# A change to a kernel

A Trainium2 kernel in raw Bass. Each change is traced through the code before it is run; then its result is given, and at the end why.

## The inputs

From the reference program:

~~~python
kernel_name = 'mk_cond_seq_d2_seqx_r4_2eda0f'
~~~

The reference program's inputs, by name, type and shape:

~~~text
x: float32 [128, 64, 256]
itok_B_0_2: int32 [128]
itok_B_0_15: int32 [128]
L0_cond_w1_nr: float32 [256, 256]
L0_cond_b1_nr: float32 [256]
L0_cond_w2_nr: float32 [256, 256]
L0_cond_b2_nr: float32 [256]
L0_cond_w1_tsr: float32 [256, 256]
L0_cond_b1_tsr: float32 [256]
L0_cond_w2_tsr: float32 [256, 256]
L0_cond_b2_tsr: float32 [256]
L0_cond_w1_sr: float32 [256, 512]
L0_cond_b1_sr: float32 [512]
L0_cond_w2_sr: float32 [512, 256]
L0_cond_b2_sr: float32 [256]
L0_cond_w3_sr: float32 [256, 256]
L0_cond_b3_sr: float32 [256]
L0_cond_gamma: float32 [256]
L0_cond_beta: float32 [256]
L1_cond_down_W: float32 [64, 256]
L1_cond_down_b: float32 [64]
L1_cond_up_W: float32 [256, 64]
L1_cond_up_b: float32 [256]
L1_cond_expert_W: float32 [16, 64, 64]
L1_cond_expert_b: float32 [16, 64]
L1_cond_domain_emb: float32 [16, 64]
L1_cond_ln_gamma: float32 [256]
L1_cond_ln_beta: float32 [256]
~~~

## The kernel

This version passes the check below. Parts that the changes do not touch are left out, as marked.

~~~python
from contextlib import ExitStack
import concourse.bass as bass
from concourse import mybir
F32 = mybir.dt.float32
F32R = mybir.dt.float32r
I32 = mybir.dt.int32
ALU = mybir.AluOpType
ACT = mybir.ActivationFunctionType
AX = mybir.AxisListType
P = 128
EPS = 1e-5
SR, NR, TSR, OTHER = range(4)
KINDS = 4
COL_B2_SR, COL_B1_NR, COL_B1_TSR, COL_B1_SR, COL_G1, COL_BETA1, COL_DOWN_B, COLS = 0, 2, 4, 6, 10, 12, 14, 15
def conditioned_layers(nc, x_feat, cond_dom, w1_sr, w2_sr, w1_two, last_w, last_b, per_feature, per_unit, out):
    B, _, KC, T = x_feat.shape
    H = KC * P
    A = per_unit.shape[0] - 1
    E = (per_unit.shape[1] - H) // (2 + 2 * A)
    TE = E + 2
    G = 4
    N = G * T
    TT = N // P
    S_MIN = B // G
    S_MAX = S_MIN + KINDS - 1
    POS = (S_MAX + 1) * G
    WIDTH = POS + 6 * G
    assert B == P and 2 * T == P and 2 * A == P and TT == 2 and KC == 2
    assert out.shape[0] == B + KINDS * (G - 1)
    with ExitStack() as ctx:
        def sb(name, shape, dt=F32):
            return ctx.enter_context(nc.sbuf_tensor(name, shape, dt))
        def ps(name, shape):
            return ctx.enter_context(nc.psum_tensor(name, shape, F32))
        def sem(name):
            return ctx.enter_context(nc.semaphore(name))
        W_DRAM = {"w1_sr": w1_sr, "w1_two": w1_two, "w2_sr": w2_sr, "last": last_w}
        W_COLS = {name: w.shape[1] for name, w in W_DRAM.items()}
        LW = KC * H
        W = {n: sb(n + "_sb", [P, c]) for n, c in W_COLS.items()}
        WH = {n: sb(n + "_hi", [P, c + LW * (n == "last")], F32R) for n, c in W_COLS.items()}
        WL = {n: sb(n + "_lo", [P, c + LW * (n == "last")], F32R) for n, c in W_COLS.items()}
        FEAT = sb("per_feature_sb", [P, COLS + KC * 2 * A + 2 * H])
        COL = FEAT[:, 0:COLS]
        DD = FEAT[:, COLS:COLS + KC * 2 * A].rearrange("p (c m) -> p c m", c=KC)
        G2 = FEAT[:, COLS + KC * 2 * A:].rearrange("p (v n) -> p v n", v=2)
        UNIT = sb("per_unit_sb", [A + 1, H + 2 * E + TE * 2 * A])
        UPB = UNIT[:, 0:H]
        EB = UNIT[0:A, H:H + E]
        EM = UNIT[0:A, H + E:H + 2 * E]
        EXP = UNIT[0:A, H + 2 * E:].rearrange("p (e m) -> p e m", e=TE)
        LB = sb("last_b_sb", [KINDS, H])
        LB_HI = sb("last_b_hi4", [KINDS, H], F32R)
        LB_LO = sb("last_b_lo4", [KINDS, H], F32R)
        LBH = sb("last_b_hi", [P, KINDS * H], F32R)
        IDI = sb("ids_i", [P, 2], I32)
        ident = sb("ident", [P, P])
        before = sb("before", [P, P])
        ones = sb("ones", [P, P])
        ones2 = sb("ones2", [P, P], F32R)
        seq_no = sb("seq_no", [P, 1])
        pos_no = sb("pos_no", [P, POS])
        sc = sb("sort_scratch", [P, 40])
        kind1 = sb("kind_onehot", [P, KINDS])
        start = sb("kind_start", [P, KINDS + 1])
        nslot_i = sb("kind_slots_i", [P, KINDS], I32)
        nslot_s = sb("kind_slots_s", [P, KINDS], I32)
        table_at = sb("table_at", [P, 1])
        kind_no = sb("kind_no", [P, 1])
        place = sb("place", [P, POS])
        below = sb("below", [P, POS])
        pad = sb("pad_scratch", [1, 4, POS])
        MOVES = sb("moves", [1, POS // G + 6, 2 * G], I32)
        IDS = sb("ids", [1, 2, WIDTH], I32)
        BND = sb("bounds", [1, KINDS], I32)
        BE = sb("expert_const", [A + 1, TE])
        CH = sb("const_hi", [TE, H], F32R)
        CL = sb("const_lo", [TE, H], F32R)
        T1 = sb("table_hi", [P, TE * H], F32R)
        T2 = sb("table_lo", [A + 2, TE * H], F32R)
        mhalf = sb("minus_half", [P, 2 * TT])
        XF = [sb(f"x{p}", [P, KC, G, T]) for p in range(2)]
        XH = [sb(f"x_hi{p}", [P, KC, G, T], F32R) for p in range(2)]
        XL = [sb(f"x_lo{p}", [P, KC, G, T], F32R) for p in range(2)]
        h1 = sb("h1", [P, 2 * KC, N])
        h1h = sb("h1_hi", [P, 2 * KC, N], F32R)
        h1l = sb("h1_lo", [P, 2 * KC, N], F32R)
        h2 = sb("h2", [P, KC, N])
        h2h = sb("h2_hi", [P, KC, N], F32R)
        h2l = sb("h2_lo", [P, KC, N], F32R)
        ZN = sb("zn", [P, TT, H])
        YT = [sb(f"yt{p}", [P, KC, N]) for p in range(2)]
        GF = [sb(f"gelu_f{p}", [P, N]) for p in range(2)]
        S = [sb(f"stack{p}", [P, TT, 3, T], F32R) for p in range(2)]
        X2 = [sb(f"stack_hi{p}", [A + 2, TT, 3, T], F32R) for p in range(2)]
        N2 = [sb(f"n{p}", [P, TT, H]) for p in range(2)]
        O = [sb(f"o{p}", [P, TT, H]) for p in range(2)]
        ST = [[sb(f"st{n}{p}", [P, TT, 6]) for p in range(2)] for n in range(2)]
        MV = [[sb(f"mv{n}{p}", [P, TT, 2]) for p in range(2)] for n in range(2)]
        VE = [sb(f"ve{p}", [P, 2, TT]) for p in range(2)]
        RS = [sb(f"rs{p}", [P, 2, TT]) for p in range(2)]
        NM = [sb(f"nm{p}", [P, TT]) for p in range(2)]
        H0 = ps("ps_h0", [P, 2, N])
        H1 = ps("ps_h1", [P, 2, N])
        ZP = [ps(f"ps_z{p}", [P, TT, H]) for p in range(2)]
        TP = ps("ps_t", [P, KC, N])
        DP = ps("ps_d", [P, 2 * N])
        UP = [ps(f"ps_u{p}", [P, TT, H]) for p in range(2)]
# ... lines 109 to 125 left out
        s_store_ids = sem("s_store_ids")
        s_lb_zero = sem("s_lb_zero")
        s_pad = sem("s_pad")
        s_const_ps = sem("s_const_ps")
        s_ct = sem("s_ct")
# ... lines 131 to 138 left out
        ld_x = [sem(f"ld_x{p}") for p in range(2)]
        st_out = [sem(f"st_out{p}") for p in range(2)]
        stored = sem("stored")
        x_hi = sem("x_hi")
        x_lo = sem("x_lo")
        x_used = sem("x_used")
# ... lines 145 to 149 left out
        h2_hi = sem("h2_hi")
        h0_full = sem("h0_full")
        h1_full = sem("h1_full")
        h2_full = sem("h2_full")
# ... lines 154 to 163 left out
        zn_act = sem("zn_act")
        t_ps = sem("t_ps")
        yt_act = sem("yt_act")
# ... lines 167 to 172 left out
        HEAD, MAIN, LATE, DRAIN = "head", "main", "late", "drain"
        HEAD_STEPS = 4
        TAIL_START = S_MIN - S_MIN % 2 - 2
        LAST_STEP = S_MAX + 4
        EARLY_PAIRS = 3
        PAIRS_IN_STEP = {-1: (3, 4), 0: (5, 6), 1: (7, 8)}
        assert TE == 2 * 9
        def steps(eng, n_slots, last_lag):
            for g in range(-1, HEAD_STEPS):
                yield g, g // 2, g % 2, HEAD
            with eng.Fori(HEAD_STEPS // 2, TAIL_START // 2) as i:
                for p in range(2):
                    yield 2 * i + p, i, p, MAIN
            with eng.Fori(TAIL_START // 2, (LAST_STEP + 1) // 2) as i:
                for p in range(2):
                    with eng.If(2 * i + p < n_slots):
                        yield 2 * i + p, i, p, LATE
                    with eng.Else():
                        with eng.If(2 * i + p < n_slots + last_lag):
                            yield 2 * i + p, i, p, DRAIN
        def pairs(where, g):
            return PAIRS_IN_STEP.get(g, ()) if where == HEAD else ()
        def table_bank(j):
            return DP[:, :].rearrange("p (e n) -> p e n", e=2) if j == 2 else UP[j % 2][:, :, :]
        def on_slot(eng, g, lag, where, n_slots):
            if (where == LATE and lag < 0) or (where == DRAIN and lag > 0):
                with eng.If(g < n_slots + lag):
                    yield g - lag
            elif where in (MAIN, LATE) or (where == HEAD and g >= lag):
                yield g - lag
        def bounds(eng):
            eng.wait_ge(s_load_ids, 1)
            _, v = nc.values_load_multi_w_load_instructions(
                BND[0:1, 0:KINDS], engines=[eng.engine], min_val=0, max_val=S_MAX,
                skip_runtime_bounds_check_because="sums of counts that add up to the number of sequences")
            return v
        def values(eng, ap, top):
            _, v = nc.values_load_multi_w_load_instructions(
                ap, engines=[eng.engine], min_val=0, max_val=top,
                skip_runtime_bounds_check_because="the entries are worked out from one-hot sums")
            return v
        flat_moves = MOVES[:, :, :].rearrange("a s m -> a (s m)")
        def kind_of(eng, slot):
            return values(eng, IDS[0:1, 1, bass.ds(slot * G, 1)], OTHER)[0]
        def pair_cols(tile):
            return tile[:, :, 0:3:2, :]
        def flat(ap):
            return ap.rearrange("p a n -> p (a n)")
        def load_sequence(eng, row, p, k):
            src = x_feat[bass.ds(row, 1), :, :, :].rearrange("a p c t -> (a p) c t")
            eng.dma_start(XF[p][:, :, k, :], src).then_inc(ld_x[p], 16)
        block = ctx.enter_context(nc.Block())
        @block.sync
        def _(sp):
            sp.dma_start(IDI[:, :], cond_dom).then_inc(s_ids_in, 16)
            for name in ("w1_sr", "w1_two"):
                sp.dma_start(W[name][:, :], W_DRAM[name]).then_inc(s_w_in[name], 16)
            def load(ids, p):
                for k in range(G):
                    load_sequence(sp, ids[k], p, k)
            def rows_to_load(slot):
                return values(sp, flat_moves[:, bass.ds(slot * 2 * G, G)], B - 1)
            def rows_to_store(slot):
                return values(sp, flat_moves[:, bass.ds((slot + 5) * 2 * G + G, G)], out.shape[0] - 1)
            sp.wait_ge(s_load_ids, 1)
            rows = values(sp, flat_moves[:, 0:G // 2], B - 1)
            for k in range(G // 2):
                load_sequence(sp, rows[k], 0, k)
            load(rows_to_load(1), 1)
            n_slots = bounds(sp)[OTHER]
            sp.wait_ge(s_lb, 1)
            sp.wait_ge(s_lbh_zero, 1)
            for row, half in enumerate((LB_HI, LB_LO)):
                sp.dma_start(LBH[row:row + 1, :].bitcast(F32), half[:, :].bitcast(F32)).then_inc(s_lb_low, 16)
            sp.wait_ge(s_ct, 1)
            sp.dma_start(T2[A:A + 1, :].bitcast(F32), CH[:, :].bitcast(F32)).then_inc(s_ct_in, 16)
            sp.dma_start(T2[A + 1:A + 2, :].bitcast(F32), CL[:, :].bitcast(F32)).then_inc(s_ct_in, 16)
            sp.wait_ge(s_store_ids, 1)
            for g, i, p, where in steps(sp, n_slots, 4):
                q = 1 - p
                if where == HEAD and g < 0:
                    continue
                if where == MAIN:
                    rows = values(sp, flat_moves[:, bass.ds((g + 2) * 2 * G, 2 * G)], out.shape[0] - 1)
                    to_load = [nc.s_assert_within(row, 0, B - 1, skip_runtime_bounds_check_because="an input's row")
                               for row in rows[0:G]]
                    to_store = rows[G:2 * G]
                for slot in on_slot(sp, g, -2, where, n_slots):
                    rows = to_load if where == MAIN else rows_to_load(slot)
                    sp.wait_ge(x_used, g + 1)
                    load(rows, p)
                for slot in on_slot(sp, g, 3, where, n_slots):
                    rows = to_store if where == MAIN else rows_to_store(slot)
                    sp.wait_ge(o_made, slot + 1)
                    for k in range(G):
                        sp.dma_start(out[bass.ds(rows[k], 1), :, :].rearrange("a t n -> (a t) n"),
                                     O[q][T * (k % 2):T * (k % 2) + T, k // 2, :]).then_inc(st_out[q], 16)
                if where in (LATE, DRAIN):
                    for slot in on_slot(sp, g, 4, where, n_slots):
                        sp.wait_ge(st_out[p], 16 * G * (i - 1))
                        sp.sem_inc(stored, 1)
        @block.gpsimd
        def _(pool):
            pool.memset(ones[:, :], 1.0)
            pool.memset(ident[:, :], 0.0).then_inc(s_const, 1)
            pool.iota(seq_no[:, :], pattern=[[0, 1]], base=0, channel_multiplier=1,
                      allow_small_or_imprecise_dtypes=True)
            pool.iota(pos_no[:, :], pattern=[[1, POS]], base=0, channel_multiplier=0,
                      allow_small_or_imprecise_dtypes=True).then_inc(s_const, 1)
            pool.wait_ge(s_const, 2)
            pool.affine_select(out=before[:, :], in_=ones[:, :], compare_op=ALU.is_gt, fill=0.0, base=0,
                               pattern=[[1, P]], channel_multiplier=-1)
            pool.affine_select(out=ident[:, :], in_=ident[:, :], compare_op=ALU.not_equal, fill=1.0, base=0,
                               pattern=[[-1, P]], channel_multiplier=1)
            pool.memset(mhalf[:, :], -0.5).then_inc(s_const, 1)
            for p in range(2):
                pool.memset(VE[p][:, :, :], 1.0).then_inc(s_ve_ones, 1)
            pool.wait_ge(s_placed, 2)
            for half in (WH["last"], WL["last"]):
                ins = pool.memset(half[:, OTHER * LW:].bitcast(F32), 0.0)
            ins.then_inc(s_zero_last, 1)
            pool.memset(LBH[:, :].bitcast(F32), 0.0).then_inc(s_lbh_zero, 1)
            b_sr, _, _, n_slots = bounds(pool)
            def low(dst, full, high, made, ready, g):
                pool.wait_ge(made, g + 1)
                pool.tensor_tensor(dst, full, high.bitcast(F32), ALU.subtract).then_inc(ready, 1)
            def power(g, p, where):
                for slot in on_slot(pool, g, 0, where, n_slots):
                    pool.wait_ge(var[0], slot + 1)
                for slot in on_slot(pool, g, 3, where, n_slots):
                    pool.wait_ge(var[1], slot + 1)
                    if where == DRAIN:
                        power_of_step(p)
                if where != DRAIN:
                    power_of_step(p)
            def power_of_step(p):
                pool.tensor_tensor(RS[p][:, :, :], VE[p][:, :, :], mhalf[:, :].rearrange("p (n t) -> p n t", n=2),
                                   ALU.pow).then_inc(rstd, 1)
            pool.wait_ge(s_ve_ones, 2)
            for g, i, p, where in steps(pool, n_slots, 3):
                q = 1 - p
                if where == HEAD and g < 0:
                    continue
                if where == DRAIN:
                    power(g, p, where)
                    continue
                with pool.If(g < b_sr):
                    for slot in on_slot(pool, g, 0, where, n_slots):
                        low(h1l[:, 0:2, :], h1[:, 0:2, :], h1h[:, 0:2, :], h0_full, h0_lo, g)
                        low(h1l[:, 2:4, :], h1[:, 2:4, :], h1h[:, 2:4, :], h1_full, h1_lo, g)
                        low(h2l[:, :, :], h2[:, :, :], h2h[:, :, :], h2_full, h2_lo, g)
                with pool.Else():
                    for slot in on_slot(pool, g, 0, where, n_slots):
                        low(h2l[:, 0, :], h2[:, 0, :], h2h[:, 0, :], h0_full, h0_lo, g)
                        low(h2l[:, 1, :], h2[:, 1, :], h2h[:, 1, :], h1_full, h1_lo, g)
                power(g, p, where)
        @block.vector
        def _(dve):
            done = [0]
            def step(ins):
                done[0] += 1
                ins.then_inc(s_prep, 1)
                dve.wait_ge(s_prep, done[0])
            C, D, LO, HI = sc[:, 0:1], sc[:, 1:2], sc[:, 2:3], sc[:, 3:4]
# ... lines 337 to 380 left out
            dve.tensor_copy(MOVES[:, 0:POS // G, 0:G],
                            ZP[0][0:1, 0, 0:POS].rearrange(by_slot, k=G)).then_inc(s_load_ids, 1)
            def weight_low(name):
                cut = slice(0, W_COLS[name])
                dve.wait_ge(s_wh[name], 1)
                dve.tensor_tensor(WL[name][:, cut], W[name][:, :], WH[name][:, cut].bitcast(F32),
                                  ALU.subtract).then_inc(s_wl[name], 1)
            weight_low("w1_sr")
            dve.wait_ge(s_ids_ps, 2)
            dve.tensor_copy(IDS[:, 1, 0:POS], ZP[1][0:1, 0, 0:POS])
            dve.tensor_scalar(pad[:, 0, :], H1[0:1, 1, 0:POS], -1.0, float(B), ALU.mult, ALU.add).then_inc(s_pad, 1)
            dve.tensor_copy(IDS[:, 0, 0:POS], H0[0:1, 1, 0:POS]).then_inc(s_ids, 1)
            dve.wait_ge(s_unit_in, 16)
            dve.tensor_tensor(BE[0:A, 0:E], EB, EM, ALU.add)
# ... lines 395 to 401 left out
            def table_low(j):
                bank = table_bank(j)
                at = slice(2 * H * j, 2 * H * (j + 1))
                dve.wait_ge(s_fold_hi, j + 1)
                dve.tensor_tensor(T2[0:A, at], flat(bank[0:A]), T1[0:A, at].bitcast(F32),
                                  ALU.subtract).then_inc(s_fold_lo, 1)
            n_slots = bounds(dve)[OTHER]
            def input_low(slot, p):
                dve.wait_ge(x_hi, slot + 1)
                dve.tensor_tensor(XL[p][:, :, :, :], XF[p][:, :, :, :], XH[p][:, :, :, :].bitcast(F32),
                                  ALU.subtract).then_inc(x_lo, 1)
            input_low(0, 0)
            weight_low("w2_sr")
            dve.wait_ge(s_pad, 1)
            step(dve.tensor_tensor(pad[:, 1, :], pad[:, 0, :], pos_no[0:1, :], ALU.add))
            step(dve.tensor_tensor(pad[:, 2, :], ZP[1][0:1, 1, 0:POS], pad[:, 1, :], ALU.mult))
            step(dve.tensor_tensor(pad[:, 3, :], pad[:, 1, :], pad[:, 2, :], ALU.subtract))
            dve.tensor_tensor(MOVES[:, 5:5 + POS // G, G:2 * G], ZP[0][0:1, 0, 0:POS].rearrange(by_slot, k=G),
                              pad[:, 3, :].rearrange(by_slot, k=G), ALU.add).then_inc(s_store_ids, 1)
            for j in range(EARLY_PAIRS):
                table_low(j)
            dve.wait_ge(s_lb_in, 16)
            step(dve.tensor_copy(LB_HI[:, :], LB[:, :]))
            dve.tensor_tensor(LB_LO[:, :], LB[:, :], LB_HI[:, :].bitcast(F32), ALU.subtract).then_inc(s_lb, 1)
            weight_low("last")
            dve.wait_ge(s_const_ps, 1)
            step(dve.tensor_copy(CH[:, :], TP[0:TE, 0, :]))
            dve.tensor_tensor(CL[:, :], TP[0:TE, 0, :], CH[:, :].bitcast(F32), ALU.subtract).then_inc(s_ct, 1)
            def first_moments(slot, p):
                dve.wait_ge(z_ps, slot + 1)
                for t in range(TT):
                    dve.bn_stats(ST[0][p][:, t, :], ZP[p][:, t, :]).then_inc(stat[0], 1)
                dve.wait_ge(stat[0], 2 * TT * slot + TT)
                dve.sem_inc(stats_seen, 1)
                for t in range(TT):
                    dve.bn_aggr(MV[0][p][:, t, :], ST[0][p][:, t, :]).then_inc(stat[0], 1)
                dve.wait_ge(stat[0], 2 * TT * slot + 2 * TT)
                dve.tensor_scalar(VE[p][:, 0, :], MV[0][p][:, :, 1], EPS, None, ALU.add).then_inc(var[0], 1)
            def minus_mean(slot, p):
                dve.wait_ge(rstd, slot + 1)
                dve.scalar_tensor_tensor(out=NM[p][:, :], in0=MV[0][p][:, :, 0], scalar=-1.0, in1=RS[p][:, 0, :],
                                         op0=ALU.mult, op1=ALU.mult).then_inc(nmr, 1)
            def second_stats(slot, p):
                dve.wait_ge(u_ps, slot + 1)
                for t in range(TT):
                    dve.bn_stats(ST[1][p][:, t, :], UP[p][:, t, :]).then_inc(stat[1], 1)
            def second_moments(slot, p, next_step):
                dve.wait_ge(stat[1], 2 * TT * slot + TT)
                dve.sem_inc(stats_seen, 1)
                for t in range(TT):
                    dve.bn_aggr(MV[1][p][:, t, :], ST[1][p][:, t, :]).then_inc(stat[1], 1)
                dve.wait_ge(stat[1], 2 * TT * slot + 2 * TT)
                dve.tensor_scalar(VE[next_step][:, 1, :], MV[1][p][:, :, 1], EPS, None, ALU.add).then_inc(var[1], 1)
                for t in range(TT):
                    ins = dve.scalar_tensor_tensor(out=N2[p][:, t, :], in0=UP[p][:, t, :],
                                                   scalar=MV[1][p][:, t, 0:1], in1=G2[:, 0, :],
                                                   op0=ALU.subtract, op1=ALU.mult)
                ins.then_inc(n2_made, 1)
            def finish(slot, g, i, p, where):
                q = 1 - p
                dve.wait_ge(rstd, g + 1)
                dve.wait_ge(n2_made, slot + 1)
                if where != HEAD or slot >= 2:
                    dve.wait_ge(st_out[q], 16 * G * (i - 2 if p == 0 else i - 1))
                for t in range(TT):
                    ins = dve.scalar_tensor_tensor(out=O[q][:, t, :], in0=N2[q][:, t, :],
                                                   scalar=RS[p][:, 1, t:t + 1], in1=G2[:, 1, :],
                                                   op0=ALU.mult, op1=ALU.add)
                ins.then_inc(o_made, 1)
            dve.wait_ge(s_ve_ones, 2)
            for g, i, p, where in steps(dve, n_slots, 3):
# ... lines 473 to 493 left out
                else:
                    for slot in on_slot(dve, g, -2, where, n_slots):
                        input_low(slot, p)
        @block.scalar
        def _(act):
            act.wait_ge(s_ids_in, 16)
            act.dma_start(UNIT[:, 0:per_unit.shape[1]], per_unit).then_inc(s_unit_in, 16)
            act.dma_start(W["w2_sr"][:, :], W_DRAM["w2_sr"]).then_inc(s_w_in["w2_sr"], 16)
            act.dma_start(FEAT[:, :], per_feature).then_inc(s_feat_in, 16)
            act.dma_start(W["last"][:, :], W_DRAM["last"]).then_inc(s_w_in["last"], 16)
            act.wait_ge(s_lb_zero, 1)
            act.dma_start(LB[0:OTHER, :], last_b).then_inc(s_lb_in, 16)
            def table_high(j):
                act.wait_ge(s_fold, j + 1)
                act.copy(T1[:, 2 * H * j:2 * H * (j + 1)], flat(table_bank(j))).then_inc(s_fold_hi, 1)
            def weight_high(name):
                act.wait_ge(s_w_in[name], 16)
                act.copy(WH[name][:, 0:W_COLS[name]], W[name][:, :]).then_inc(s_wh[name], 1)
            weight_high("w1_sr")
            act.wait_ge(s_load_ids, 1)
            rows = values(act, flat_moves[:, G // 2:G], B - 1)
            for k in range(G // 2):
                load_sequence(act, rows[k], 0, G // 2 + k)
            weight_high("w1_two")
            weight_high("w2_sr")
            for j in range(EARLY_PAIRS):
                table_high(j)
            act.wait_ge(s_feat_in, 16)
            b_sr, _, _, n_slots = bounds(act)
            act.wait_ge(s_ids, 1)
            act.wait_ge(s_stack, 2)
            def gelu(full, high, src, col, high_ready, full_ready):
                n = len(src)
                for dst, ready in ((high, high_ready), (full, full_ready)):
                    for m in range(n):
                        ins = act.activation(dst[:, m, :], src[m], ACT.Gelu, bias=COL[:, bass.ds(col + m, 1)])
                    ins.then_inc(ready, 1)
            def normalise(slot, p):
                act.wait_ge(nmr, slot + 1)
                for t in range(TT):
                    ins = act.activation(ZN[:, t, :], ZP[p][:, t, :], ACT.Identity, bias=NM[p][:, t:t + 1],
                                         scale=RS[p][:, 0, t:t + 1])
                ins.then_inc(zn_act, 1)
            def input_high(slot, i, p):
                act.wait_ge(ld_x[p], 16 * G * (i + 1))
                act.copy(XH[p][:, :, :, :], XF[p][:, :, :, :]).then_inc(x_hi, 1)
            input_high(0, 0, 0)
            for g, i, p, where in steps(act, n_slots, 1):
                q = 1 - p
                for slot in on_slot(act, g, 0, where, n_slots):
                    with act.If(g < b_sr):
                        act.wait_ge(h2_ps, g + 1)
                        gelu(h2[:, :, :], h2h[:, :, :], [ZP[p][:, 0, :], ZP[p][:, 1, :]], COL_B2_SR, h2_hi, h2_full)
                if not (where == HEAD and g < 0):
                    for j in pairs(where, g):
                        table_high(j)
                for slot in on_slot(act, g, 1, where, n_slots):
                    act.wait_ge(t_ps, slot + 1)
                    for c in range(KC):
                        ins = act.activation(YT[q][:, c, :], TP[:, c, :], ACT.Identity,
                                             bias=COL[:, COL_BETA1 + c:COL_BETA1 + c + 1],
                                             scale=COL[:, COL_G1 + c:COL_G1 + c + 1])
                    ins.then_inc(yt_act, 1)
                if where != DRAIN:
                    with act.If(g + 1 < b_sr):
                        act.wait_ge(h0_ps, g + 2)
                        gelu(h1[:, 0:2, :], h1h[:, 0:2, :], [H0[:, 0, :], H0[:, 1, :]], COL_B1_SR, h0_hi, h0_full)
                        act.wait_ge(h1_ps, g + 2)
                        gelu(h1[:, 2:4, :], h1h[:, 2:4, :], [H1[:, 0, :], H1[:, 1, :]], COL_B1_SR + 2, h1_hi, h1_full)
                    with act.Else():
                        for slot in on_slot(act, g, -1, where, n_slots):
                            col = 2 * kind_of(act, slot)
                            act.wait_ge(h0_ps, g + 2)
                            gelu(h2[:, 0:1, :], h2h[:, 0:1, :], [H0[:, 0, :]], col, h0_hi, h0_full)
                            act.wait_ge(h1_ps, g + 2)
                            gelu(h2[:, 1:2, :], h2h[:, 1:2, :], [H1[:, 0, :]], col + 1, h1_hi, h1_full)
                if where == HEAD and g < 0:
                    weight_high("last")
# ... lines 572 to 587 left out
        def _(pe):
            def table_pair(j):
                bank = table_bank(j)
                if j >= EARLY_PAIRS:
                    pe.wait_ge(s_fold_lo, j - 1)
                for e in range(2):
                    ins = pe.matmul(bank[:, e, :], EXP[:, 2 * j + e, :], UPB[0:A, :], start=True, stop=True)
                ins.then_inc(s_fold, 1)
# ... lines 596 to 599 left out
            pe.wait_ge(s_placed, 2)
            pe.matmul(ZP[0][0:1, 0, 0:POS], seq_no[:, :], place[:, :], start=True, stop=True).then_inc(s_ids_ps, 1)
            pe.matmul(ZP[1][0:1, 1, 0:POS], ones[:, 0:1], place[:, :], start=True, stop=True)
            pe.matmul(H0[0:1, 1, 0:POS], table_at[:, :], place[:, :], start=True, stop=True)
            pe.matmul(ZP[1][0:1, 0, 0:POS], kind_no[:, :], place[:, :], start=True, stop=True)
            pe.matmul(H1[0:1, 1, 0:POS], ones[:, 0:1], below[:, :], start=True, stop=True).then_inc(s_ids_ps, 1)
            pe.wait_ge(s_unit_in, 16)
            table_pair(0)
            pe.wait_ge(s_weights, 1)
            pe.matmul(TP[0:TE, 0, :], BE[:, :], UPB, start=True, stop=True).then_inc(s_const_ps, 1)
            table_pair(1)
            table_pair(2)
            pe.wait_ge(s_ids, 1)
            b_sr, b_nr, b_tsr, n_slots = bounds(pe)
            def products(out_ap, lhs, rhs, first, last):
                for n, (a, b) in enumerate(((0, 0), (0, 1), (1, 0))):
                    ins = pe.matmul(out_ap, lhs[a], rhs[b], start=first and n == 0, stop=last and n == 2)
                return ins
            def weight(name, row, width, c, m):
                at = slice((row + c) * width + m * P, (row + c) * width + (m + 1) * P)
                return WH[name][:, at], WL[name][:, at]
            def weights_ready(where, slot, *names):
                if where == HEAD and slot < 2:
                    for name in names:
                        pe.wait_ge(s_wl[name], 1)
            def first_layer(name, row, g, p, per_bank):
                for m in range(2 * per_bank):
                    bank, ready = ((H0, h0_ps), (H1, h1_ps))[m // per_bank]
                    for c in range(KC):
                        ins = products(bank[:, m % per_bank, :], weight(name, row, 2 * per_bank * P, c, m),
                                       (flat(XH[p][:, c, :, :]), flat(XL[p][:, c, :, :])), c == 0, c == KC - 1)
                    if m % per_bank == per_bank - 1:
                        ins.then_inc(ready, 1)
            def residual(bank, source):
                for t in range(TT):
                    for c in range(KC):
                        ins = pe.matmul(bank[:, t, c * P:(c + 1) * P], source(t, c), ident[:, :],
                                        start=(t == 0 and c == 0), stop=False,
                                        is_transpose=True)
                return ins
            def bank_free(slot):
                if not (isinstance(slot, int) and slot == 0):
                    pe.wait_ge(zn_act, slot)
            def input_tile(p):
                return lambda t, c: flat(XF[p][:, c, 2 * t:2 * t + 2, :])
            def last_layer(kind, highs, lows, p, first):
                residual(ZP[p], lambda t, c: flat(XF[p][:, c, 2 * t:2 * t + 2, :])).then_inc(x_used, 1)
                if first:
                    pe.wait_ge(s_lb_low, 32)
                pe.matmul(ZP[p][:, :, :], ones2[:, :],
                          LBH[:, bass.ds(kind * H, H)].unsqueeze(1).to_broadcast([P, TT, H]),
                          start=False, stop=False)
                def rows(half, c):
                    return half[:, bass.ds(kind * LW + c * H, H)]
                highs()
                for t in range(TT):
                    for c in range(KC):
                        for half in (WH["last"], WL["last"]):
                            pe.matmul(ZP[p][:, t, :], h2h[:, c, t * P:(t + 1) * P], rows(half, c),
                                      start=False, stop=False)
                lows()
                for t in range(TT):
                    for c in range(KC):
                        ins = pe.matmul(ZP[p][:, t, :], h2l[:, c, t * P:(t + 1) * P], rows(WH["last"], c),
                                        start=False, stop=(t == TT - 1 and c == KC - 1))
                ins.then_inc(z_ps, 1)
            def transposes(slot, where):
                if where == HEAD and slot == 0:
                    pe.wait_ge(s_ct, 1)
                pe.wait_ge(zn_act, slot + 1)
                for c in range(KC):
                    for t in range(TT):
                        ins = pe.transpose(TP[:, c, t * P:(t + 1) * P], ZN[:, t, c * P:(c + 1) * P], ident[:, :])
                ins.then_inc(t_ps, 1)
            def expert(slot, p, where):
                at = values(pe, IDS[0:1, 0, bass.ds(slot * G, G)], (TE - 1) * H)
                if where == HEAD and slot == 0:
                    pe.wait_ge(s_ct_in, 32)
                    pe.wait_ge(s_fold_lo, TE // 2)
                    pe.wait_ge(s_stack, 2)
                if where != HEAD or slot >= 2:
                    pe.wait_ge(n2_made, slot - 1)
                residual(UP[p], lambda t, c: YT[p][:, c, t * P:(t + 1) * P])
                pe.wait_ge(s_made, slot + 1)
                for t in range(TT):
                    for d in range(2):
                        for stack, table in ((S[p], T1), (X2[p], T2)):
                            ins = pe.matmul(UP[p][:, t, :], flat(stack[:, t, :, :])[:, d * T:d * T + P],
                                            table[:, bass.ds(at[2 * t + d], H)], start=False,
                                            stop=(table is T2 and t == TT - 1 and d == 1))
                ins.then_inc(u_ps, 1)
            def adapter(g, p, where):
                for slot in on_slot(pe, g, 1, where, n_slots):
                    transposes(slot, where)
                for slot in on_slot(pe, g, 2, where, n_slots):
                    expert(slot, p, where)
                for j in pairs(where, g):
                    table_pair(j)
            def start_layer_0(name, row, g, q, per_bank, where):
                for slot in on_slot(pe, g, -1, where, n_slots):
                    weights_ready(where, g + 1, name)
                    pe.wait_ge(x_lo, g + 2)
                    first_layer(name, row, g, q, per_bank)
            def finish_sr(g, p, where):
                weights_ready(where, g, "w2_sr")
                for half, (high, low) in enumerate(((h0_hi, h0_lo), (h1_hi, h1_lo))):
                    chunks = (2 * half, 2 * half + 1)
                    pe.wait_ge(high, g + 1)
                    for m in range(KC):
                        for c in chunks:
                            for n, w in enumerate(weight("w2_sr", 0, H, c, m)):
                                pe.matmul(ZP[p][:, m, :], w, h1h[:, c, :], start=(m == c == n == 0), stop=False)
                    pe.wait_ge(low, g + 1)
                    for m in range(KC):
                        for c in chunks:
                            ins = pe.matmul(ZP[p][:, m, :], weight("w2_sr", 0, H, c, m)[0], h1l[:, c, :],
                                            start=False, stop=(m == KC - 1 and c == 2 * KC - 1))
                ins.then_inc(h2_ps, 1)
                adapter(g, p, where)
                weights_ready(where, g, "last")
                pe.wait_ge(h2_full, g + 1)
                last_layer(SR, lambda: None, lambda: pe.wait_ge(h2_lo, g + 1), p,
                           where == HEAD and g == 0)
            def finish_other(g, p, where):
                for slot in on_slot(pe, g, 0, where, n_slots):
                    kind = kind_of(pe, slot)
                    weights_ready(where, g, "last")
                    last_layer(kind, lambda: pe.wait_ge(h1_hi, g + 1), lambda: pe.wait_ge(h1_lo, g + 1), p,
                               where == HEAD and g == 0)
                adapter(g, p, where)
            def by_next_kind(g, q, where, before):
                with pe.If(g + 1 < b_nr):
                    before()
                    start_layer_0("w1_two", 0, g, q, 1, where)
                with pe.Else():
                    before()
                    start_layer_0("w1_two", KC, g, q, 1, where)
            for g, i, p, where in steps(pe, n_slots, 2):
                q = 1 - p
                if where == HEAD and g == 0:
                    pe.wait_ge(s_zero_last, 1)
                    pe.wait_ge(s_store_ids, 1)
                if where == HEAD and g == 1:
                    for name in W:
                        pe.wait_ge(s_wl[name], 1)
                if where == HEAD and g < 0:
                    with pe.If(b_sr > 0):
                        start_layer_0("w1_sr", 0, g, q, 2, where)
                    with pe.Else():
                        by_next_kind(g, q, where, lambda: None)
                elif where == DRAIN:
                    adapter(g, p, where)
                else:
                    with pe.If(g >= b_sr):
                        by_next_kind(g, q, where, lambda: finish_other(g, p, where))
                    with pe.Else():
                        finish_sr(g, p, where)
                        with pe.If(g + 1 < b_sr):
                            start_layer_0("w1_sr", 0, g, q, 2, where)
                        with pe.Else():
                            by_next_kind(g, q, where, lambda: None)
                if where == HEAD and g < 0:
                    for j in pairs(where, g):
                        table_pair(j)
                for slot in on_slot(pe, g, 1, where, n_slots):
                    pe.wait_ge(yt_act, slot + 1)
                    for c in range(KC):
                        ins = pe.matmul(DP[:, 0:N], DD[:, c, :], YT[q][:, c, :],
                                        start=(c == 0), stop=(c == KC - 1))
                    ins.then_inc(d_ps, 1)
def kernel(**inputs):
    import numpy as np
    import concourse.bacc as bacc
    from concourse.bass_utils import run_bass_kernel_spmd as run
    v = {k: np.ascontiguousarray(a) for k, a in inputs.items()}
    x = v["x"]
    B, T, H = x.shape
    KC = H // P
    PADDING = 3 * KINDS
    def vector(name):
        return v[name].reshape(-1, P).T
    def weights(*names):
        return np.concatenate([v[n].reshape(-1, P, v[n].shape[1]).transpose(1, 0, 2).reshape(P, -1) for n in names],
                              axis=1)
    def every_row(a, rows=P):
        return np.broadcast_to(a.reshape(1, -1), (rows, a.size))
    up = v["L1_cond_up_W"].T
    A, E = v["L1_cond_down_W"].shape[0], v["L1_cond_expert_W"].shape[0]
    down = v["L1_cond_down_W"].T.reshape(KC, P, A).transpose(1, 0, 2)
    down_b = v["L1_cond_down_b"].reshape(A, 1)
    expert = v["L1_cond_expert_W"].transpose(1, 0, 2)
# ... lines 791 to 812 left out
    for name, a in data.items():
        a = np.ascontiguousarray(a)
        arrays[f"in_{name}"] = a
        args.append(nc.dram_tensor(f"in_{name}", a.shape, mybir.dt.from_np(a.dtype), kind="ExternalInput").ap())
    args.append(nc.dram_tensor("out_0", (B + PADDING, T, H), F32, kind="ExternalOutput").ap())
# ... lines 818 to 821 left out
~~~

## The check

Each version is built for the chip and then run in the instruction-level simulator with its race detector on. The run must end, and the outputs must be finite and agree with the reference within bounds. A version can fail by a data race, a semaphore race, a deadlock, NaN or inf, wrong values, a read of memory that it has not written, or a refusal by the build. The simulator fills memory that was never written with NaN and refuses most reads of bytes that still belong to an earlier tile.

## Change 1, to the kernel above

~~~diff
--- before.py
+++ after.py
@@ -70,7 +70,7 @@
         place = sb("place", [P, POS])
         below = sb("below", [P, POS])
         pad = sb("pad_scratch", [1, 4, POS])
-        MOVES = sb("moves", [1, POS // G + 6, 2 * G], I32)
+        MOVES = sb("moves", [1, POS // G + 8, 2 * G], I32)
         IDS = sb("ids", [1, 2, WIDTH], I32)
         BND = sb("bounds", [1, KINDS], I32)
         BE = sb("expert_const", [A + 1, TE])
@@ -233,7 +233,7 @@
             def rows_to_load(slot):
                 return values(sp, flat_moves[:, bass.ds(slot * 2 * G, G)], B - 1)
             def rows_to_store(slot):
-                return values(sp, flat_moves[:, bass.ds((slot + 5) * 2 * G + G, G)], out.shape[0] - 1)
+                return values(sp, flat_moves[:, bass.ds((slot + 7) * 2 * G + G, G)], out.shape[0] - 1)
             sp.wait_ge(s_load_ids, 1)
             rows = values(sp, flat_moves[:, 0:G // 2], B - 1)
             for k in range(G // 2):
@@ -248,28 +248,31 @@
             sp.dma_start(T2[A:A + 1, :].bitcast(F32), CH[:, :].bitcast(F32)).then_inc(s_ct_in, 16)
             sp.dma_start(T2[A + 1:A + 2, :].bitcast(F32), CL[:, :].bitcast(F32)).then_inc(s_ct_in, 16)
             sp.wait_ge(s_store_ids, 1)
-            for g, i, p, where in steps(sp, n_slots, 4):
+            rows_of_step = {}
+            for g, i, p, where in steps(sp, n_slots, 5):
                 q = 1 - p
-                if where == HEAD and g < 0:
-                    continue
                 if where == MAIN:
-                    rows = values(sp, flat_moves[:, bass.ds((g + 2) * 2 * G, 2 * G)], out.shape[0] - 1)
-                    to_load = [nc.s_assert_within(row, 0, B - 1, skip_runtime_bounds_check_because="an input's row")
-                               for row in rows[0:G]]
-                    to_store = rows[G:2 * G]
-                for slot in on_slot(sp, g, -2, where, n_slots):
-                    rows = to_load if where == MAIN else rows_to_load(slot)
-                    sp.wait_ge(x_used, g + 1)
-                    load(rows, p)
-                for slot in on_slot(sp, g, 3, where, n_slots):
+                    if p == 0:
+                        rows = values(sp, flat_moves[:, bass.ds((g + 3) * 2 * G, 4 * G)], out.shape[0] - 1)
+                        for step in range(2):
+                            at = step * 2 * G
+                            rows_of_step[step] = (
+                                [nc.s_assert_within(row, 0, B - 1, skip_runtime_bounds_check_because="an input's row")
+                                 for row in rows[at:at + G]], rows[at + G:at + 2 * G])
+                    to_load, to_store = rows_of_step[p]
+                for slot in on_slot(sp, g, 4, where, n_slots):
                     rows = to_store if where == MAIN else rows_to_store(slot)
                     sp.wait_ge(o_made, slot + 1)
                     for k in range(G):
                         sp.dma_start(out[bass.ds(rows[k], 1), :, :].rearrange("a t n -> (a t) n"),
-                                     O[q][T * (k % 2):T * (k % 2) + T, k // 2, :]).then_inc(st_out[q], 16)
+                                     O[p][T * (k % 2):T * (k % 2) + T, k // 2, :]).then_inc(st_out[p], 16)
+                for slot in on_slot(sp, g, -3, where, n_slots):
+                    rows = to_load if where == MAIN else rows_to_load(slot)
+                    sp.wait_ge(x_used, g + 2)
+                    load(rows, q)
                 if where in (LATE, DRAIN):
-                    for slot in on_slot(sp, g, 4, where, n_slots):
-                        sp.wait_ge(st_out[p], 16 * G * (i - 1))
+                    for slot in on_slot(sp, g, 5, where, n_slots):
+                        sp.wait_ge(st_out[q], 16 * G * (i - 2 if p == 0 else i - 1))
                         sp.sem_inc(stored, 1)
         @block.gpsimd
         def _(pool):
@@ -411,12 +414,15 @@
                 dve.tensor_tensor(XL[p][:, :, :, :], XF[p][:, :, :, :], XH[p][:, :, :, :].bitcast(F32),
                                   ALU.subtract).then_inc(x_lo, 1)
             input_low(0, 0)
+            dve.wait_ge(s_const_ps, 1)
+            step(dve.tensor_copy(CH[:, :], TP[0:TE, 0, :]))
+            dve.tensor_tensor(CL[:, :], TP[0:TE, 0, :], CH[:, :].bitcast(F32), ALU.subtract).then_inc(s_ct, 1)
             weight_low("w2_sr")
             dve.wait_ge(s_pad, 1)
             step(dve.tensor_tensor(pad[:, 1, :], pad[:, 0, :], pos_no[0:1, :], ALU.add))
             step(dve.tensor_tensor(pad[:, 2, :], ZP[1][0:1, 1, 0:POS], pad[:, 1, :], ALU.mult))
             step(dve.tensor_tensor(pad[:, 3, :], pad[:, 1, :], pad[:, 2, :], ALU.subtract))
-            dve.tensor_tensor(MOVES[:, 5:5 + POS // G, G:2 * G], ZP[0][0:1, 0, 0:POS].rearrange(by_slot, k=G),
+            dve.tensor_tensor(MOVES[:, 7:7 + POS // G, G:2 * G], ZP[0][0:1, 0, 0:POS].rearrange(by_slot, k=G),
                               pad[:, 3, :].rearrange(by_slot, k=G), ALU.add).then_inc(s_store_ids, 1)
             for j in range(EARLY_PAIRS):
                 table_low(j)
@@ -424,9 +430,6 @@
             step(dve.tensor_copy(LB_HI[:, :], LB[:, :]))
             dve.tensor_tensor(LB_LO[:, :], LB[:, :], LB_HI[:, :].bitcast(F32), ALU.subtract).then_inc(s_lb, 1)
             weight_low("last")
-            dve.wait_ge(s_const_ps, 1)
-            step(dve.tensor_copy(CH[:, :], TP[0:TE, 0, :]))
-            dve.tensor_tensor(CL[:, :], TP[0:TE, 0, :], CH[:, :].bitcast(F32), ALU.subtract).then_inc(s_ct, 1)
             def first_moments(slot, p):
                 dve.wait_ge(z_ps, slot + 1)
                 for t in range(TT):
@@ -516,10 +519,14 @@
                 load_sequence(act, rows[k], 0, G // 2 + k)
             weight_high("w1_two")
             weight_high("w2_sr")
+            b_sr, _, _, n_slots = bounds(act)
+            def input_high(slot, i, p):
+                act.wait_ge(ld_x[p], 16 * G * (i + 1))
+                act.copy(XH[p][:, :, :, :], XF[p][:, :, :, :]).then_inc(x_hi, 1)
+            input_high(0, 0, 0)
             for j in range(EARLY_PAIRS):
                 table_high(j)
             act.wait_ge(s_feat_in, 16)
-            b_sr, _, _, n_slots = bounds(act)
             act.wait_ge(s_ids, 1)
             act.wait_ge(s_stack, 2)
             def gelu(full, high, src, col, high_ready, full_ready):
@@ -534,16 +541,12 @@
                     ins = act.activation(ZN[:, t, :], ZP[p][:, t, :], ACT.Identity, bias=NM[p][:, t:t + 1],
                                          scale=RS[p][:, 0, t:t + 1])
                 ins.then_inc(zn_act, 1)
-            def input_high(slot, i, p):
-                act.wait_ge(ld_x[p], 16 * G * (i + 1))
-                act.copy(XH[p][:, :, :, :], XF[p][:, :, :, :]).then_inc(x_hi, 1)
-            input_high(0, 0, 0)
             for g, i, p, where in steps(act, n_slots, 1):
                 q = 1 - p
                 for slot in on_slot(act, g, 0, where, n_slots):
                     with act.If(g < b_sr):
                         act.wait_ge(h2_ps, g + 1)
-                        gelu(h2[:, :, :], h2h[:, :, :], [ZP[p][:, 0, :], ZP[p][:, 1, :]], COL_B2_SR, h2_hi, h2_full)
+                        gelu(h2[:, :, :], h2h[:, :, :], [TP[:, 0, :], TP[:, 1, :]], COL_B2_SR, h2_hi, h2_full)
                 if not (where == HEAD and g < 0):
                     for j in pairs(where, g):
                         table_high(j)
@@ -637,13 +640,17 @@
                                         start=(t == 0 and c == 0), stop=False,
                                         is_transpose=True)
                 return ins
-            def bank_free(slot):
-                if not (isinstance(slot, int) and slot == 0):
-                    pe.wait_ge(zn_act, slot)
             def input_tile(p):
                 return lambda t, c: flat(XF[p][:, c, 2 * t:2 * t + 2, :])
+            def input_residual(g, q, where):
+                for slot in on_slot(pe, g, -1, where, n_slots):
+                    pe.wait_ge(x_lo, g + 2)
+                    if where == HEAD and g < 0:
+                        pe.wait_ge(s_store_ids, 1)
+                    elif where != HEAD or g >= 1:
+                        pe.wait_ge(zn_act, g)
+                    residual(ZP[q], input_tile(q)).then_inc(x_used, 1)
             def last_layer(kind, highs, lows, p, first):
-                residual(ZP[p], lambda t, c: flat(XF[p][:, c, 2 * t:2 * t + 2, :])).then_inc(x_used, 1)
                 if first:
                     pe.wait_ge(s_lb_low, 32)
                 pe.matmul(ZP[p][:, :, :], ones2[:, :],
@@ -691,10 +698,20 @@
             def adapter(g, p, where):
                 for slot in on_slot(pe, g, 1, where, n_slots):
                     transposes(slot, where)
+                input_residual(g, 1 - p, where)
                 for slot in on_slot(pe, g, 2, where, n_slots):
                     expert(slot, p, where)
                 for j in pairs(where, g):
                     table_pair(j)
+            def adapter_of_sr(g, p, where):
+                input_residual(g, 1 - p, where)
+                for slot in on_slot(pe, g, 2, where, n_slots):
+                    expert(slot, p, where)
+                for j in pairs(where, g):
+                    table_pair(j)
+                pe.wait_ge(h2_full, g + 1)
+                for slot in on_slot(pe, g, 1, where, n_slots):
+                    transposes(slot, where)
             def start_layer_0(name, row, g, q, per_bank, where):
                 for slot in on_slot(pe, g, -1, where, n_slots):
                     weights_ready(where, g + 1, name)
@@ -702,22 +719,25 @@
                     first_layer(name, row, g, q, per_bank)
             def finish_sr(g, p, where):
                 weights_ready(where, g, "w2_sr")
+                if where == HEAD and g == 0:
+                    pe.wait_ge(s_ct, 1)
+                elif where != HEAD or g >= 2:
+                    pe.wait_ge(yt_act, g - 1)
                 for half, (high, low) in enumerate(((h0_hi, h0_lo), (h1_hi, h1_lo))):
                     chunks = (2 * half, 2 * half + 1)
                     pe.wait_ge(high, g + 1)
                     for m in range(KC):
                         for c in chunks:
                             for n, w in enumerate(weight("w2_sr", 0, H, c, m)):
-                                pe.matmul(ZP[p][:, m, :], w, h1h[:, c, :], start=(m == c == n == 0), stop=False)
+                                pe.matmul(TP[:, m, :], w, h1h[:, c, :], start=(m == c == n == 0), stop=False)
                     pe.wait_ge(low, g + 1)
                     for m in range(KC):
                         for c in chunks:
-                            ins = pe.matmul(ZP[p][:, m, :], weight("w2_sr", 0, H, c, m)[0], h1l[:, c, :],
+                            ins = pe.matmul(TP[:, m, :], weight("w2_sr", 0, H, c, m)[0], h1l[:, c, :],
                                             start=False, stop=(m == KC - 1 and c == 2 * KC - 1))
                 ins.then_inc(h2_ps, 1)
-                adapter(g, p, where)
+                adapter_of_sr(g, p, where)
                 weights_ready(where, g, "last")
-                pe.wait_ge(h2_full, g + 1)
                 last_layer(SR, lambda: None, lambda: pe.wait_ge(h2_lo, g + 1), p,
                            where == HEAD and g == 0)
             def finish_other(g, p, where):
@@ -738,7 +758,6 @@
                 q = 1 - p
                 if where == HEAD and g == 0:
                     pe.wait_ge(s_zero_last, 1)
-                    pe.wait_ge(s_store_ids, 1)
                 if where == HEAD and g == 1:
                     for name in W:
                         pe.wait_ge(s_wl[name], 1)
@@ -761,6 +780,7 @@
                 if where == HEAD and g < 0:
                     for j in pairs(where, g):
                         table_pair(j)
+                    input_residual(g, q, where)
                 for slot in on_slot(pe, g, 1, where, n_slots):
                     pe.wait_ge(yt_act, slot + 1)
                     for c in range(KC):
~~~

### Trace

**Step 1. Hunks in order.**
- `MOVES` grows from `POS // G + 6` to `+ 8` slots.
- `rows_to_store` offset goes from 5 to 7.
- SP loop: last lag 5, no skip at g = -1, `MAIN` reads 4G indices at p == 0, stores move to lag 4 (`O[p]`, `st_out[p]`), loads to lag -3 (`XF[q]`, wait `x_used` g + 2), `stored` at lag 5.
- DVE: `CH`/`CL` block moves up; store half of `MOVES` starts at slot 7.
- ACT: `bounds` and `input_high(0, 0, 0)` move before the early `table_high`; the layer-2 gelu reads `TP`.
- PE: residual leaves `last_layer` for `input_residual` one step early; `adapter_of_sr`; layer 2 into `TP`; `s_store_ids` wait moves to g = -1.

**Step 2. MOVES indices.** B = 128 and G = 4 give S_MIN = 32, S_MAX = 35, POS = 144, and 36 + 8 = 44 slots of 8 words, 352 words. The store half occupies slots 7..42. `MAIN` runs g = 4..29. At g = 4, `bass.ds((g + 3) * 2 * G, 4 * G)` covers slots 7 and 8: load rows of slots 7 and 8, store rows of slots 0 and 1. That is lag -3 and lag 4 for both steps. The last trip, g = 28, reads slots 31 and 32. Range bounds at g = 39: store (35 + 7) * 8 + 8 = 344, load 42 * 8 + 4 = 340, both within 352. The growth is 64 bytes per partition.

**Step 3. Does MAIN load a slot that does not exist?** At g = 29 it loads slot 32 unconditionally, while n_slots may be 32. Positions 128..131 lie within the 144 that `MOVES[:, 0:POS // G, 0:G]` copies, and one-hot sums of an unplaced position give row 0, a legal row. The wait is `x_used` 31, and slot 30 exists. So the extra load would only fill `XF[0]` after its last reader. With n_slots = 35, `LATE` loads 33 and 34 at g = 30 and 31. No slot is missed or doubled.

**Step 4. SP parity and counts.** At g = -1, p = 1 and q = 0: slot 2 goes to `XF[0]` after `x_used` 1. HEAD g = 0..3 loads slots 3..6, and MAIN continues with 7. DVE `finish` at slot + 3 writes `O[q]`, whose index is the slot's parity; SP at slot + 4 has p equal to that parity. For lag 5, p = 0: slot 2i - 5 is odd, the (i - 2)th of its parity, matching `i - 2`. For p = 1: slot 2i - 4, count i - 1. The last slot, 34, is closed at g = 39, which is LAST_STEP. `finish` waits for the store of slot - 2; SP issues that at step slot + 2, before the step slot + 3 in which DVE needs it. The next store of one parity needs an `o_made` that follows that wait, so `st_out` increments of two slots do not mix.

**Step 5. Early x_used.** It used to follow `first_layer` of the same slot; now at step g the residual of slot g + 1 precedes `start_layer_0` of slot g + 1. Can ACT overwrite `XH[q]` with slot g + 3 while `first_layer(g + 1)` reads it? ACT at step g waits `h0_ps` and `h1_ps` g + 2, and `h1_ps` comes with the last product of `first_layer(g + 1)`. The in-loop `input_high` call is in the omitted lines; at the lag -2 that DVE's `input_low` shows, slot g + 3 belongs to ACT step g + 1, after that wait. `XL` follows through `x_hi`. `XF` itself: PE waits `x_lo` g + 2 before the residual, so the ACT and DVE reads are finished before the new load.

**Step 6. ZP.** At g = -1 the residual goes to `ZP[0]` after `s_store_ids`, whose DVE operation is the last reader of the ids in `ZP[0]` and, through the `step` chain, follows the read of `ZP[1]`. At g = 0 `ZP[1]` needs no new wait because PE has already passed that one. At g = 1, `zn_act` 1 means slot 0 is normalised out of `ZP[0]`; at g = 10, `zn_act` 10 covers slot 9, the former owner of the bank. `nmr` puts the `bn_stats` reads before normalisation. Between residual and `last_layer`, does anything clear the bank's bits? Layer 2 now starts in `TP`, and other starts go to `UP`, `H0`, `H1`, `DP` and, for the next slot's residual, the other `ZP` bank. The PSUM page of the Trainium skill says a start clears only its own 2 KiB bank, so the partial sum survives.

**Step 7. TP.** `TP` is [P, 2, 256] fp32, one bank. One start at m == c == n == 0 clears the bank; m = 1 then overwrites where bits are clear and accumulates afterwards. Readers: `CH`/`CL` finish before `s_ct`, waited at g = 0. At step g, `yt_act` g - 1 covers slot g - 2, and the transposes of slot g - 1 come only after `h2_full` g + 1, when both gelu passes over `TP` have ended. At step g + 1 `yt_act` g covers slot g - 1. At g = 1 no `yt_act` is due, since slot 0's transposes come later in that step. From an SR step to another kind: PE ends each step with `yt_act` slot + 1 before the `DP` matmul, so `TP` is free for the next transposes.

**Step 8. Is there a cycle?** SR step g: PE emits `h2_ps`, then `input_residual` (`x_lo` of slot g + 1, shown lag -2, DVE step g - 1; `zn_act` g, slot g - 1), `expert` for slot g - 2 (`s_made` and `n2_made` of earlier steps), pairs, then `h2_full`. ACT does the gelu first, then `table_high`, then `yt`, in the same order. At g = 1 `table_pair(8)` needs `s_fold_lo` 7, tables through 6, which were paired at g = 0. DVE's body is partly omitted, but these products are wanted by no earlier PE step than before, except `x_lo`, whose slot 1 has its shown place at g = -1.

Startup: DVE waits `s_const_ps`; PE reaches it after `s_weights`, whose producer is omitted (probably beside `BE`, above the moved block). ACT's `input_high(0)` needs 64 on `ld_x[0]`: two loads from SP and two from ACT, all issued. `s_store_ids` does not depend on PE's residual. SP at g = -1 waits `x_used` 1 after its `s_lb` and `s_ct` work, neither of which needs SP's loop.

**Step 9. ZN, h2, YT.** Normalisation of slot g cannot overwrite `ZN` before slot g - 1 is transposed: ACT waits `t_ps` for slot g - 1 first. `h2` for slot g is written after `h2_ps`, behind `last_layer(g - 1)` in PE order. `YT[q]` is rewritten after `t_ps`, later than the expert of slot g - 3. `DRAIN` calls `input_residual` with lag -1, and `on_slot` yields nothing there.

**Step 10. Registers.** SP holds 16 loaded row values through a MAIN pair. The Trainium skill does not say how many fit. The old body loaded 8 in each of two steps, so the growth lies in lifetime only.

**Step 11. Weighing.** No fault was found. The riskiest new access is the overwrite of `XH[q]`/`XF[q]` after the earlier `x_used`, closed by ACT's `h1_ps` wait and PE's `x_lo` wait. Next is the shared `TP` bank, closed by `h2_full` and `yt_act`. What remains is register pressure and the omitted ACT and DVE lines. The forecast is a pass.

Verdict before the run: it passes the check (chance of passing: 83 in 100).

### Result

The version passed the check.

## Why change 1 passed

A near version failed with a data race:

~~~text
RaceCondition: Single-core race (core 0)
READ(x1) without proper synchronization with prior op WRITE(x1) that updates ld_x1 to 16, but this READ only waited on ld_x1 >= 0. The prior op is SDMA packets on HWDGE queue of SP (qSPDynamicHW) engines 0,1,2,3,4,5,6,7,8,9,10,11,12,13,14,15 (#5 on engine 0).
Prior Instruction I-84 :  SP DMACopy out=[dt.float32@x1_set:[[512, 128], [256, 2], [1, 64]], R64[SP_bcreg0_lo:SP_bcreg0_hi]] in=[dt.float32@in_x_feat_set:R[SP_tmp_82][[64, 256], [1, 1], [1, 64]], R64[SP_bcreg0_lo:SP_bcreg0_hi]] queue=qSPDynamicHW mode=Copy oob_is_err=True cce_op=AluOpType.bypass single_packet=False ant_dge_precooked=False  update:S[ld_x1]+=16
[cut]
~~~

From that version to this one:

~~~diff
--- before.py
+++ after.py
@@ -645,6 +645,6 @@
             def input_residual(g, q, where):
                 for slot in on_slot(pe, g, -1, where, n_slots):
+                    pe.wait_ge(x_lo, g + 2)
                     if where == HEAD and g < 0:
-                        pe.wait_ge(x_lo, 1)
                         pe.wait_ge(s_store_ids, 1)
                     elif where != HEAD or g >= 1:
~~~

The riskiest move puts the residual ahead of the wait that used to cover it. In the old kernel `last_layer` ran `residual(ZP[p], ...)` for a slot one step after `start_layer_0` had done `pe.wait_ge(x_lo, g + 2)` for that slot. Now, from g = 0 on, `input_residual` reads `XF[q]` of slot g + 1 inside `adapter` or `adapter_of_sr`, before `start_layer_0` of step g.

What keeps it right is its own `pe.wait_ge(x_lo, g + 2)`. DVE increments `x_lo` after `x_hi`, and ACT increments `x_hi` after waiting `ld_x[p]` for `16 * G * (i + 1)`. The wait therefore orders the DMA before the read, and the ACT and DVE reads before the later reload.

The near version waited only `pe.wait_ge(x_lo, 1)`, and only at g < 0. At g = 0 PE read `x1` for slot 1 with nothing ordering it after SP's load. The message matches: a read of `x1` that waited on `ld_x1 >= 0`, after a DMA that updates `ld_x1` to 16. The reader is cut off; it is likely the PE residual at g = 0. The deciding rule comes from the code and the message: a consumer on another engine must be ordered, directly or through a chain, after the DMA's completion, here by a wait on its semaphore.

On a chip. No chip run of this version is shown, and a pass in the simulator leaves that open.

The trace in hindsight. The forecast was right. Step 5 names the deciding line, "PE waits `x_lo` g + 2 before the residual", but uses it only for the reload after the reads. It never states that the line also orders the residual after the load, which is the race the near version shows.

Step 8 is false in "wanted by no earlier PE step than before, except `x_lo`". `start_layer_0` already waited `x_lo` g + 2 in step g, so the wait is only earlier within that step. Step 5's "precedes `start_layer_0` of slot g + 1" does not hold at g = -1, where `input_residual` comes after `start_layer_0`.

The slot, `MOVES`, `st_out` and `TP` counts recompute correctly. Steps 4, 5, 8 and 9 lean on left-out lines (the calls of `finish`, `input_high` and `normalise`, and what increments `s_weights`). The pass settles, for the build and the simulator, the register doubt of step 10 and that the startup of step 8 does not deadlock; it does not show where `s_weights` is incremented.

To carry over. When a read of a DMA-filled buffer moves earlier on its engine, list the waits that stood before its old place. Check that each step at the new place waits for that slot's own load, not only the first step.
